# A change to a kernel

A Trainium2 kernel in raw Bass. Each change is traced through the code before it is run; then its result is given, and at the end why.

## The inputs

The reference program's inputs, by name, type and shape:

~~~text
L0_attn_x: float32 [8, 1024, 256]
L0_attn_w_qkva: float32 [768, 256]
L0_attn_gamma: float32 [256]
L0_ffn_router_w: float32 [256, 8]
L0_ffn_w0_kernel: float32 [8, 256, 1368]
L0_ffn_w1_kernel: float32 [8, 256, 1368]
L0_ffn_wo_kernel: float32 [8, 1368, 256]
~~~

## The kernel

This version passes the check below. Parts that the changes do not touch are left out, as marked.

~~~python
from contextlib import ExitStack
import numpy as np
import concourse.bass as bass
from concourse import mybir
F32 = mybir.dt.float32
F32R = mybir.dt.float32r
BF16 = mybir.dt.bfloat16
I32 = mybir.dt.int32
ALU = mybir.AluOpType
ACT = mybir.ActivationFunctionType
AXX = mybir.AxisListType.X
P = 128
# ... lines 13 to 18 left out
class Turn:
    def __init__(self, value):
        self.value = value
    def plus(self, n):
        return Turn(self.value + n)
    @property
    def parity(self):
        return self.value % 2
def wait(eng, sem, turn, per, more):
    if turn.value * per + more > 0:
        eng.wait_ge(sem, turn.value * per + more)
class Chain:
    def __init__(self, eng, sem, per):
        self.eng, self.sem, self.per = eng, sem, per
# ... lines 33 to 42 left out
def build(nc, x_in, w_qkva, gamma_in, router_in, w0_in, w1_in, wo_in, out):
    G, S, D = x_in.shape
    E, _, H = w0_in.shape
    CAP = (2 * S // E + 3) // 4 * 4
    KD = D // P
    TILES = S // P
    HT = TILES // 2
    T = HT * P
    NCH = 3 * D // P
# ... lines 52 to 58 left out
    FJ = T // P
    NTOK = G * S
    UCOL = 2 * KD * P
    WCOL = UCOL + D
    STAGES = 4
    XSLOTS = 3
    XG = TILES * D
# ... lines 66 to 69 left out
    x2_rows = [nc.dram_tensor(f"x2_rows{t}", [2 * S + 1, D], F32, kind="Internal").ap() for t in range(FT)]
    out_rows = out.rearrange("g s c -> (g s) c")
    with ExitStack() as ctx:
        def sb(name, shape, dt=F32):
            return ctx.enter_context(nc.sbuf_tensor(name, shape, dt))
        def sem(name):
            return ctx.enter_context(nc.semaphore(name))
        xring = sb("xring", [P, XSLOTS * XG])
        rows2 = sb("rows2", [P, 2, FJ, D])
        rows = sb("rows", [P, 2, TILES, D])
        sb("lead", [P, LEAD])
        xn = sb("xn", [P, HT, D])
        def ahead(name):
# ... lines 83 to 86 left out
        xThi = ahead("xThi")
        xTlo = ahead("xTlo")
        wThi = sb("wThi", [P, KD, 3 * D], F32R)
        wTlo = sb("wTlo", [P, KD, 3 * D], F32R)
# ... lines 91 to 96 left out
        wo = sb("wo", [P, HC, 2, D], F32R)
# ... lines 98 to 100 left out
        ident = sb("ident", [P, P])
        before = sb("before", [P, P], BF16)
# ... lines 103 to 105 left out
        halves = sb("halves", [P, 2, HT])
# ... lines 107 to 111 left out
        mv1 = sb("mv1", [P, 2, HT, 2])
        ve1 = sb("ve1", [P, 2, HT])
        sc1 = sb("sc1", [P, 2, 2, HT])
        nb1 = sb("nb1", [P, 2, 2, HT])
# ... lines 116 to 135 left out
        part = sb("part", [P, FJ, D])
# ... lines 137 to 141 left out
        zero = sb("zero", [P, D // P])
        wraw = rows[:, 0].rearrange("p j c -> p (j c)")[:, 0:NCH * D].rearrange("p (c d) -> p c d", c=NCH)
        ysb = xring[:, 0:2 * FJ * D].rearrange("p (b j c) -> p b j c", b=2, j=FJ)
        gel = sig
        hf = y[:, 0]
        bank = [ctx.enter_context(nc.psum_tensor(f"bank{i}", [P, 512], F32)) for i in range(8)]
        tA = bank[0:2]
        pa, pkv, pq = bank[2], bank[3], bank[4]
        tC = bank[5:7]
        lg = bank[7][:, 0:TILES * E]
        cum = bank[7][:, 128:128 + 2 * (TILES + 1) * E].rearrange("p (k t e) -> p k t e", k=2, e=E)
        tot = cum[:, 0, TILES, :]
        tr = bank[0]
        yb = [bank[4], bank[1], bank[5], bank[7]]
        def in_drain(e, t):
            return e == 0 and t < 2
        KEPT = range(5, HC)
        SPARE = {5: 0, 6: 1, 7: 2}
        assert (HC, KEPT[-1], UCOL) == (11, 10, T)
        def final(e, t):
            return e == E - 1 and t == FT - 1
        def h_high(e, t, hc):
            if final(e, t) and hc in SPARE:
                return whi[:, SPARE[hc], :]
            return hhi[:, hc % 3, :]
        def h_low(e, t, hc):
# ... lines 168 to 173 stand in the diff
            return bank[3]
        def y_half(e, t, j):
            if in_drain(e, t):
                return yb[j // 2][:, (j % 2) * D:(j % 2 + 1) * D]
            return yb[j][:, 0:D]
        def bank_user(e, t, hc):
            c = HC * t + hc
            return c - 1 if in_drain(e, t) or (e, t, hc) == (0, 2, 0) else c - 2
        x_loaded = [sem(f"x_loaded{h}") for h in range(2)]
        consts_loaded = sem("consts_loaded")
        wq_loaded = sem("wq_loaded")
        consts_made = sem("consts_made")
        fill_made = sem("fill_made")
# ... lines 187 to 192 stand in the diff
        consts_raw = sem("consts_raw")
        stats_chain1 = sem("stats_chain1")
        stats_chain2 = sem("stats_chain2")
        choose_chain = sem("choose_chain")
        place_chain = sem("place_chain")
        gate_chain = sem("gate_chain")
        stats1 = sem("stats1")
        pow1 = sem("pow1")
        fac1 = sem("fac1")
        norm1 = sem("norm1")
        t1 = sem("t1")
        split_hi = sem("split_hi")
        split_lo = sem("split_lo")
        a_done = sem("a_done")
        kv_done = sem("kv_done")
        q_done = sem("q_done")
# ... lines 209 to 252 left out
        def xslot(g, h, j, n=1):
            at = (g.value % XSLOTS) * XG + (h * HT + j) * D
            return xring[:, bass.ds(at, n * D)]
        def pipeline(stage_fn):
            for i in range(-2, G):
                stage_fn(Turn(i))
        before_last, last_group = Turn(G - 2), Turn(G - 1)
        SCATTERED = 16 * 2 * HT
        def wait_scattered(eng, g, h):
            if g.value >= 2:
                eng.wait_ge(scattered[h][g.parity], SCATTERED * (g.value // 2))
        def live(i, ahead):
            return 0 <= i.value + ahead < G
# ... lines 266 to 268 left out
        def weight_loads(sync, e, hc):
# ... lines 270 to 272 left out
            for k, w in enumerate((w0_in, w1_in)):
# ... lines 274 to 287 left out
        def _(sync):
            def ring_half(g, h):
                at = (g.value % XSLOTS) * XG + h * HT * D
                return xring[:, bass.ds(at, HT * D)].rearrange("p (j c) -> p j c", j=HT)
            def load_x(g, h):
                if g.value >= XSLOTS:
# ... lines 294 to 296 left out
                sync.dma_start(
                    ring_half(g, h),
                    x_in[bass.ds(g.value, 1), h * T:(h + 1) * T, :].rearrange("o (j p) c -> p (o j) c", p=P),
                ).then_inc(x_loaded[h], 16)
            def store_x1(g, h):
                wait(sync, x1_done, g, 2, h + 1)
                wait(sync, x1_stored[h], g, 16, 0)
                sync.dma_start(
                    out[bass.ds(g.value, 1), h * T:(h + 1) * T, :].rearrange("o (j p) c -> p (o j) c", p=P),
# ... lines 306 to 311 left out
            def store_x2(g, h):
                wait(sync, norm2, g, 2, h + 1)
                wait(sync, x2_stored[h], g, 16, 0)
                at = g.parity * S + h * T
                sync.dma_start(x2_rows[g.value // 2][at:at + T, :].rearrange("(j p) c -> p j c", p=P),
                               rows[:, g.parity, h * HT:(h + 1) * HT, :]).then_inc(x2_stored[h], 16)
# ... lines 318 to 324 left out
            load_x(Turn(0), 0)
            sync.dma_start(wraw, w_qkva.rearrange("(c p) d -> p c d", p=P)).then_inc(wq_loaded, 16)
            sync.dma_start(gamma[:, :], gamma_in.rearrange("(k p) -> p k", p=P),
                           allow_slow_non_contiguous=True).then_inc(consts_loaded, 16)
            load_x(Turn(0), 1)
            sync.dma_start(router[:, :, :], router_in.rearrange("(k p) e -> p k e", p=P)).then_inc(consts_loaded, 16)
            load_x(Turn(1), 0)
            load_x(Turn(1), 1)
            for hc in range(STAGES):
                weight_loads(sync, 0, hc)
            load_x(Turn(2), 0)
            load_x(Turn(2), 1)
            sync.wait_ge(fill_made, 1)
            empty_slots()
            def step(i):
                for h in range(2):
                    store_x1(i.plus(-1), h)
                    store_x2(i.plus(-1), h)
                    if i.value + 2 < G:
# ... lines 344 to 355 left out
            step(Turn(1))
            first_weights(5, 7)
            step(Turn(2))
            first_weights(7, 9)
            step(Turn(3))
            first_weights(9, 11)
            step(Turn(4))
            load_records(0, 0)
            step(Turn(5))
            step(Turn(6))
            load_records(0, 1)
            step(Turn(G - 1))
            step(Turn(G))
# ... lines 369 to 371 left out
            def expert(e, last):
                for t in range(FT):
                    if e > 0 and t == 0:
                        load_records(e, FT - 1)
                    elif t > 0 and not last:
# ... lines 377 to 383 left out
        def _(pool):
            pool.sem_inc(rows_free, FREE_ROWS)
            pool.memset(ident[:, :], 0.0).then_inc(consts_raw, 1)
            pool.memset(before[:, :], 1.0).then_inc(consts_raw, 1)
            pool.wait_ge(consts_raw, 2)
            pool.affine_select(out=ident[:, :], in_=ident[:, :], compare_op=ALU.not_equal, fill=1.0, base=0,
# ... lines 390 to 392 left out
            pool.memset(halves[:, :, :], -0.5)
            pool.memset(ones[:, :], 1.0)
            pool.memset(records[:, :, :, :], 0.0).then_inc(consts_raw, 1)
            pool.memset(zero[:, :], 0.0)
            pool.memset(fill[:, :, :, :], 0.0).then_inc(consts_raw, 1)
            pool.wait_ge(consts_raw, 4)
            pool.iota(fill[:, :, :, SRC].bitcast(I32), pattern=[[0, 2], [0, FJ]], base=2 * S, channel_multiplier=0)
            pool.iota(records[:, :, :, SRC].bitcast(I32), pattern=[[S, 2], [P, TILES]], base=0, channel_multiplier=1)
            pool.iota(fill[:, 0, :, TOK].bitcast(I32), pattern=[[1, FJ]], base=NTOK - T, channel_multiplier=FJ)
            pool.iota(fill[:, 1, :, TOK].bitcast(I32), pattern=[[1, FJ]], base=0,
                      channel_multiplier=FJ).then_inc(fill_made, 1)
            pool.iota(rank[:, :], pattern=[[-1, E]], base=E, channel_multiplier=0,
                      allow_small_or_imprecise_dtypes=True)
            pool.iota(dump[:, :, :].rearrange("p g t -> p (g t)"), pattern=[[P, 4 * TILES]], base=NSLOT, channel_multiplier=1,
                      allow_small_or_imprecise_dtypes=True)
            pool.iota(tokid[:, :], pattern=[[P, TILES]], base=0, channel_multiplier=1,
                      allow_small_or_imprecise_dtypes=True)
# ... lines 410 to 421 stand in the diff
                wait(pool, stats2, g, 2, h + 1)
                pool.tensor_tensor(sc2[:, h, :], ve2[:, h, :], halves[:, 0, :], ALU.pow).then_inc(pow2, 1)
            def landed(n):
                g, t = divmod(n, TILES)
                pool.wait_ge(scattered[t // HT][g % 2], SCATTERED * (g // 2) + 16 * 2 * (t % HT + 1))
            def scatter(a, b):
                for n in range(a, b):
                    g, t = Turn(n // TILES), n % TILES
                    if n == 0:
                        pool.wait_ge(emptied, 16 * 2 * FT)
                    elif (n - a) % 2 == 0:
                        landed(n - 1)
                    if t == 0:
                        wait(pool, routed, g, 1, 1)
                    for k in range(2):
                        pool.indirect_dma_start(
                            slots[:, :], bass.IndirectOffsetOnAxis(sloti[:, g.parity, k, t:t + 1], 0),
                            records[:, g.parity, t, :], None).then_inc(scattered[t // HT][g.parity], 16)
# ... lines 440 to 452 left out
            def step(i):
                A, C = (live(i, n) for n in (1, -1))
                n = FIRST + PER_STEP * (i.value - 3)
                if i.value == -2:
# ... lines 457 to 459 left out
                if A:
                    powers1(i.plus(1))
                if i.value == G - 1:
# ... lines 463 to 471 left out
                elif i.value == 2:
# ... lines 473 to 486 left out
            def expert(e, last):
                for t in range(FT):
                    if t + 2 < FT:
                        gather(e, t + 2)
                    elif not last:
# ... lines 492 to 494 left out
                    for j in range(FJ):
                        pool.wait_ge(y_read, FT * FJ * e + FJ * t + j + 1 + FJ)
                        idx = slot_records[:, t, j, TOK:TOK + 1].bitcast(I32)
                        pool.indirect_dma_start(out_rows, bass.IndirectOffsetOnAxis(idx, 0),
                                                ysb[:, t % 2, j, :], None, compute_op=ALU.add).then_inc(added, 16)
                    pool.wait_ge(added, 16 * FJ * FT * e + 16 * FJ * (t + 1))
                    pool.sem_inc(rows_free, 1)
                    if (e, t) == (0, 0):
                        scatter(TILES * (G - 1), TILES * G)
            experts(pool, expert)
        @block.scalar
        def _(act):
            act.sem_inc(y_read, FJ)
            act.wait_ge(consts_made, 1)
            act.activation(nb2[:, 0, 0:1], halves[:, 0, 0:1], ACT.Sigmoid)
            def sigmoid(g, h, ch):
# ... lines 511 to 524 stand in the diff
                    act.wait_ge(consts_loaded, 32)
                wait(act, t1, g, 2, h + 1)
                for k in range(KD):
                    act.activation(xThi[:, h, k, :], tA[k][:, :], ACT.Copy, scale=gamma[:, k:k + 1]).then_inc(split_hi, 1)
            def normalise2(g, h):
                wait(act, fac2, g, 2, h + 1)
                wait(act, x2_stored[h], g, 16, -16)
                wait(act, t2, g, 2, h - 3)
                for j in range(HT):
                    last = act.activation(rows[:, g.parity, h * HT + j, :], xslot(g, h, j), ACT.Identity,
                                          bias=nb2[:, h, j:j + 1], scale=sc2[:, h, j:j + 1])
                last.then_inc(norm2, 1)
            def read_t2(g, h):
                wait(act, t2, g, 2, h + 1)
                wait(act, logits, g, 2, h)
                for k in range(KD):
                    act.activation(x2nT[:, k, :], tC[k][:, :], ACT.Copy).then_inc(x2nT_done, 1)
# ... lines 542 to 553 stand in the diff
                act.activation(wo[:, hc, 0, :], stage[:, hc % STAGES, UCOL:WCOL], ACT.Copy).then_inc(w_hi0, 1)
            def prepare(e, t, k):
                act.wait_ge(ft, KD * FT * e + KD * t + k + 1)
                act.activation(xThi[:, t % 2, k, :], tr[:, :], ACT.Copy).then_inc(fx_hi, 1)
            def step(i):
                A, B, C, Dg = live(i, 1), live(i, 0), live(i, -1), live(i, -2)
# ... lines 560 to 572 stand in the diff
                if B:
                    sigmoid(i, 0, 1)
                if C:
                    normalise2(i.plus(-1), 0)
                if A:
                    normalise1(i.plus(1), 0)
                if B:
                    sigmoid(i, 1, 0)
                if A:
                    split1(i.plus(1), 0)
                if i.value == G - 1:
                    wait(act, q_done, i, 4, 2)
                    prepare(0, 0, 0)
                if C:
                    read_t2(i.plus(-1), 0)
                    normalise2(i.plus(-1), 1)
                if B:
                    sigmoid(i, 1, 1)
                if i.value == G - 1:
# ... lines 592 to 594 left out
                if A:
# ... lines 596 to 613 left out
            def next_weights(e, hc):
                staged(act, e + 1, hc)
                act.wait_ge(down, HC * FT * e + HC * (FT - 1) + hc + 1 + FREE_DOWN)
                act.activation(whi[:, hc, :], stage[:, hc % STAGES, 0:UCOL], ACT.Copy)
                act.activation(wo[:, hc, 0, :], stage[:, hc % STAGES, UCOL:WCOL], ACT.Copy).then_inc(w_hi, 1)
            def expert(e, last):
                for t in range(FT):
                    fetch = t == FT - 1 and not last
                    for hc in range(HC):
# ... lines 623 to 633 left out
                        act.activation(h_high(e, t, hc)[0:n, :], hf[0:n, hc % 2, :], ACT.Copy).then_inc(h_hi, 1)
                        if hc in PREPARE and (t < FT - 1 or not last):
                            prepare(*(e, t + 1) if t < FT - 1 else (e + 1, 0), PREPARE.index(hc))
# ... lines 637 to 649 left out
                    for j in range(FJ):
                        if final(e, t):
                            act.wait_ge(final_rows, j + 1)
                        elif j == FJ - 1:
# ... lines 654 to 657 left out
                        if in_drain(e, t) or final(e, t):
                            if j == FJ // 2 and not final(e, t):
                                act.wait_ge(down, HC * FT * e + HC * (t + 1) + FREE_DOWN)
                            act.activation(ysb[:, t % 2, j, :], y_half(e, t, j), ACT.Copy,
                                           scale=gslot[:, t % 2, j:j + 1]).then_inc(y_read, 1)
                        else:
                            act.activation(part[:, j, :], yb[j][:, D:2 * D], ACT.Copy,
# ... lines 665 to 667 left out
        def _(dve):
            dve.sem_inc(w_split, HC)
            dve.sem_inc(mul_done, FREE_MUL)
            in_stats1 = Chain(dve, stats_chain1, 4)
            in_stats2 = Chain(dve, stats_chain2, 4)
            in_gate = Chain(dve, gate_chain, FT + 1)
            MIN_VAR = LN_EPS * NORM_MIN ** 2 / D
            def statistics1(g, h, a=0, b=HT):
                wait(dve, x_loaded[h], g, 16, 16)
                for j in range(a, b):
                    last = dve.bn_stats(st1[:, h, j, :], xslot(g, h, j))
                if b == HT:
                    last.then_inc(stats_chain1, 1)
            def spread1(g, h):
                wait(dve, stats_chain1, g, 4, 2 * h + 1)
                for j in range(HT):
                    last = dve.bn_aggr(mv1[:, h, j, :], st1[:, h, j, :])
                last.then_inc(stats_chain1, 1)
            def variance1(g):
# ... lines 687 to 702 stand in the diff
                                         in1=xThi[:, h, k, :].bitcast(F32), op0=ALU.mult,
                                         op1=ALU.subtract).then_inc(split_lo, 1)
            def scan(g, h, ch):
                n = 2 * h + ch + 1
                wait(dve, sig_done, g, 4, n)
                wait(dve, kv_done, g, 4, n)
                dve.tensor_tensor_scan(y[:, h, ch, :], sig[:, ch, :], pkv[:, :],
                                       0.0 if h == 0 else y[:, 0, ch, T - 1:T], ALU.mult, ALU.add).then_inc(scan_done, 1)
            def outputs(g, h, ch):
                n = 2 * h + ch + 1
                wait(dve, scan_done, g, 4, n)
                wait(dve, q_done, g, 4, n)
                wait(dve, back, g, 2, h - 1)
                dve.tensor_tensor(z[:, h, ch, :], pq[:, :], y[:, h, ch, :], ALU.mult).then_inc(z_done, 1)
            def residual(g, h, m):
                wait(dve, back, g, 2, h + 1)
# ... lines 719 to 736 left out
            def factors2(g, h):
                wait(dve, pow2, g, 2, h + 1)
                dve.scalar_tensor_tensor(out=nb2[:, h, :], in0=mv2[:, h, :, 0], scalar=-1.0, in1=sc2[:, h, :],
                                         op0=ALU.mult, op1=ALU.mult).then_inc(fac2, 1)
# ... lines 741 to 750 left out
            def choice(g, n):
# ... lines 752 to 754 left out
                elif n == 2:
# ... lines 756 to 760 left out
                elif n == 1:
                    dve.tensor_tensor(dl[:, :, :], lg3, over_experts(mx[:, :]), ALU.subtract).then_inc(shifted, 1)
                elif n == 2:
                    dve.reduce_sum(sm[:, :], ex[:, :, :], AXX).then_inc(choose_chain, 1)
                elif n == 3:
                    dve.reciprocal(rs[:, :], sm[:, :]).then_inc(choose_chain, 1)
                elif n == 4:
                    dve.tensor_tensor(raw[:, :, :], ex[:, :, :], over_experts(rs[:, :]), ALU.mult).then_inc(choose_chain, 1)
                elif n in (5, 11):
                    dve.reduce_max(gate[:, k, :], p[:, :, :], AXX).then_inc(choose_chain, 1)
                elif n in (6, 12):
                    dve.tensor_tensor(eq[:, :, :], p[:, :, :], over_experts(gate[:, k, :]),
                                      ALU.is_equal).then_inc(choose_chain, 1)
                elif n in (7, 13):
                    dve.tensor_tensor(dl[:, :, :], eq[:, :, :], ranks, ALU.mult).then_inc(choose_chain, 1)
                elif n in (8, 14):
                    dve.reduce_max(top[:, k, :], dl[:, :, :], AXX).then_inc(choose_chain, 1)
                elif n == 9:
                    dve.tensor_tensor(first_mask, dl[:, :, :], over_experts(top[:, 0, :]),
                                      ALU.is_equal).then_inc(choose_chain, 1)
                elif n == 10:
                    dve.scalar_tensor_tensor(out=flat(ex[:, :, :]), in0=flat(first_mask), scalar=0.0,
                                             in1=flat(raw[:, :, :]), op0=ALU.is_equal,
                                             op1=ALU.mult).then_inc(choose_chain, 1)
# ... lines 785 to 790 left out
            def placing(g, n):
                row = records[:, g.parity]
# ... lines 793 to 796 left out
                elif n == 1:
                    dve.tensor_tensor(pos[:, 0, :, :], cum[:, 0, 0:TILES, :], first_mask, ALU.mult)
                elif n == 2:
# ... lines 800 to 803 left out
                elif n == 3:
                    wait(dve, cum_read, g, 1, 1)
                    dve.tensor_tensor(pos[:, 1, :, :], pos[:, 1, :, :], second_mask, ALU.mult).then_inc(place_chain, 1)
                elif n == 4:
# ... lines 808 to 810 left out
                elif n == 5:
# ... lines 812 to 814 left out
                    dve.scalar_tensor_tensor(out=row_gates, in0=psel[:, :, :], scalar=float(CAP), in1=gate[:, :, :],
                                             op0=ALU.is_lt, op1=ALU.mult).then_inc(place_chain, 1)
                elif n == 6:
                    dve.scalar_tensor_tensor(out=slotf[:, :, :], in0=top[:, :, :], scalar=-float(ESLOTS),
                                             in1=psel[:, :, :], op0=ALU.mult, op1=ALU.add).then_inc(place_chain, 1)
                elif n == 7:
                    wait(dve, place_chain, g, 7, 5)
                    dve.scalar_tensor_tensor(out=slotf[:, :, :].rearrange("p k t -> p (k t)"),
                                             in0=slotf[:, :, :].rearrange("p k t -> p (k t)"),
                                             scalar=float(E * ESLOTS + g.value * CAP), in1=dump[:, g.parity],
                                             op0=ALU.add, op1=ALU.subtract).then_inc(place_chain, 1)
                elif n == 8:
                    wait(dve, place_chain, g, 7, 6)
                    dve.scalar_tensor_tensor(out=slotf[:, :, :], in0=row_gates, scalar=0.0, in1=slotf[:, :, :],
                                             op0=ALU.not_equal, op1=ALU.mult).then_inc(place_chain, 1)
                elif n == 9:
                    wait(dve, place_chain, g, 7, 7)
                    dve.tensor_tensor(sloti[:, g.parity].rearrange("p k t -> p (k t)"),
                                      slotf[:, :, :].rearrange("p k t -> p (k t)"), dump[:, g.parity], ALU.add)
                elif n == 10:
                    dve.tensor_scalar(row[:, :, EX1], top[:, 0, :], -1.0, float(E), ALU.mult, ALU.add)
# ... lines 836 to 847 stand in the diff
                dve.scalar_tensor_tensor(out=gsel[:, 0, :], in0=record[:, :, EX1], scalar=expert_no[:, :],
                                         in1=record[:, :, GT1], op0=ALU.is_equal, op1=ALU.mult)
                in_gate.begin(Turn(e), t)
                in_gate.link(dve.scalar_tensor_tensor(out=gsel[:, 1, :], in0=record[:, :, EX1],
                                                      scalar=expert_no[:, :], in1=record[:, :, GT2],
                                                      op0=ALU.not_equal, op1=ALU.mult))
                dve.tensor_tensor(gslot[:, t % 2, :], gsel[:, 0, :], gsel[:, 1, :], ALU.add).then_inc(gate_done, 1)
            def prepare(e, t, k):
                p = t % 2
                dve.wait_ge(fx_hi, KD * FT * e + KD * t + k + 1)
                dve.tensor_tensor(xTlo[:, p, k, :], tr[:, :], xThi[:, p, k, :].bitcast(F32),
                                  ALU.subtract).then_inc(fx_lo, 1)
            def first_weights(hc):
                dve.wait_ge(w_hi0, hc + 1)
                dve.tensor_tensor(wlo[:, hc, :], stage[:, hc % STAGES, 0:UCOL], whi[:, hc, :].bitcast(F32),
                                   ALU.subtract)
                dve.tensor_tensor(wo[:, hc, 1, :], stage[:, hc % STAGES, UCOL:WCOL], wo[:, hc, 0, :].bitcast(F32),
                                   ALU.subtract).then_inc(w_split0, 1)
# ... lines 866 to 890 stand in the diff
                if C:
                    for j in range(HT):
                        statistics2(back1, 0, j)
                    spread2(back1, 0)
                    variance2(back1, 0)
                if Dg:
                    choose(back2, 0, 2)
                scan(i, 0, 0)
                if i.value == G - 1:
# ... lines 900 to 906 stand in the diff
                if Dg:
                    choose(back2, 2, 3)
                split1(i, 1, 0)
                if Dg:
                    choose(back2, 3, 4)
                split1(i, 1, 1)
                if Dg:
                    choose(back2, 4, 5)
                scan(i, 0, 1)
# ... lines 916 to 921 stand in the diff
                    residual(back1, 1, 0)
                if Dg:
                    choose(back2, 7, 8)
                if C:
                    residual(back1, 1, 1)
                if Dg:
                    choose(back2, 8, 9)
                for j in range(HT):
                    if C:
                        statistics2(back1, 1, j)
                    if Dg:
                        choose(back2, 9 + j, 10 + j)
                if C:
                    spread2(back1, 1)
                if Dg:
                    choose(back2, 13, 14)
                if C:
                    variance2(back1, 1)
                if Dg:
                    choose(back2, 14, 16)
                scan(i, 1, 0)
# ... lines 943 to 948 stand in the diff
                    place(back2, 4, 5)
                if A:
                    split1(ahead, 0, 0)
                if Dg:
                    place(back2, 5, 7)
                if A:
                    split1(ahead, 0, 1)
                if i.value == G - 1:
                    gates(0, 0)
                    prepare(0, 0, 0)
                if Dg:
                    place(back2, 7, 8)
                if S:
                    statistics1(first, 0, 0, 2)
                if Dg:
                    place(back2, 8, 9)
                if S:
                    statistics1(first, 0, 2, HT)
                if Dg:
                    place(back2, 9, 12)
                if S:
                    spread1(first, 0)
                scan(i, 1, 1)
                for hc in first_chunks.get(i.value - 1, ()):
                    first_weights(hc)
                if i.value == G - 1:
# ... lines 975 to 977 left out
            for i in range(G):
                step(Turn(i))
# ... lines 980 to 1030 left out
            def rows_out(e, t):
                dve.wait_ge(rows_free, FT * e + t + 1)
                for j in range(FJ):
                    dve.wait_ge(part_done, FJ * (FT * e + t - 2) + j + 1)
                    dve.scalar_tensor_tensor(out=ysb[:, t % 2, j, :], in0=y_half(e, t, j),
                                             scalar=gslot[:, t % 2, j:j + 1], in1=part[:, j, :],
                                             op0=ALU.mult, op1=ALU.add).then_inc(y_read, 1)
            def next_weights(e, hc):
                dve.wait_ge(w_hi, HC * e + hc + 1)
                dve.tensor_tensor(wlo[:, hc, :], stage[:, hc % STAGES, 0:UCOL], whi[:, hc, :].bitcast(F32),
                                  ALU.subtract)
                dve.tensor_tensor(wo[:, hc, 1, :], stage[:, hc % STAGES, UCOL:WCOL], wo[:, hc, 0, :].bitcast(F32),
                                  ALU.subtract).then_inc(w_split, 1)
            def expert(e, last):
                for t in range(FT):
                    fetch = t == FT - 1 and not last
                    for hc in range(HC):
# ... lines 1048 to 1051 left out
                        dve.tensor_tensor(hf[0:n, hc % 2, :], up_value(e, t, hc)[0:n, :], gel[0:n, hc % 2, :],
                                          ALU.mult).then_inc(mul_done, 1)
                        dve.wait_ge(h_hi, HC * FT * e + c + 1)
                        dve.tensor_tensor(h_low(e, t, hc)[0:n, :], hf[0:n, hc % 2, :], h_high(e, t, hc)[0:n, :].bitcast(F32),
                                          ALU.subtract).then_inc(h_lo, 1)
# ... lines 1057 to 1059 left out
                            gates(e, t + 1)
                        elif hc == PREPARE[0] and not last:
                            in_gate.begin(Turn(e), FT)
                            in_gate.link(dve.tensor_scalar(expert_no[:, :], expert_no[:, :], 1.0, None, ALU.add))
                            gates(e + 1, 0)
                        if hc in PREPARE and (t < FT - 1 or not last):
                            prepare(*(e, t + 1) if t < FT - 1 else (e + 1, 0), PREPARE.index(hc))
                        if fetch and hc >= 3:
                            next_weights(e, hc - 3)
                        if e > 0 and t == 0 and hc < 3:
                            next_weights(e - 1, HC - 3 + hc)
                    if not (in_drain(e, t) or final(e, t)):
                        rows_out(e, t)
            experts(dve, expert)
        @block.tensor
        def _(pe):
# ... lines 1076 to 1091 stand in the diff
                    wait(pe, sig_done, g, 4, n)
                    project(pa, 2, h, ch).then_inc(a_done, 1)
                elif part == "kv":
                    wait(pe, scan_done, g, 4, n)
                    project(pkv, 1, h, ch).then_inc(kv_done, 1)
                else:
                    wait(pe, z_done, g, 4, n)
                    project(pq, 0, h, ch).then_inc(q_done, 1)
# ... lines 1100 to 1115 stand in the diff
            def transpose_back(g, h):
                wait(pe, z_done, g, 4, 2 * h + 2)
                if h == 0:
                    wait(pe, x2nT_done, g, 4, 0)
                else:
                    wait(pe, x1_done, g, 2, 1)
                for j in range(HT):
                    for k in range(KD):
                        at = (j % 2) * D + k * P
                        last = pe.transpose(tC[j // 2][:, at:at + P], z[:, h, k, j * P:(j + 1) * P], ident[:, :])
                last.then_inc(back, 1)
            def transpose2(g, h):
                wait(pe, norm2, g, 2, h + 1)
                if h == 0:
                    wait(pe, x1_done, g, 2, 2)
                else:
                    wait(pe, x2nT_done, g, 4, 2)
                for j in range(HT):
                    for k in range(KD):
                        last = pe.transpose(tC[k][:, j * P:(j + 1) * P], rows[:, g.parity, h * HT + j, k * P:(k + 1) * P], ident[:, :])
                last.then_inc(t2, 1)
            def route(g, h):
                wait(pe, x2nT_done, g, 4, 2 * h + 2)
                if (g.value, h) == (0, 0):
                    pe.wait_ge(consts_loaded, 32)
                wait(pe, cum_read, g, 1, 0)
                for j in range(HT):
                    for k in range(KD):
                        at = (h * HT + j) * E
                        last = pe.matmul(lg[:, at:at + E], x2nT[:, k, j * P:(j + 1) * P], router[:, k, :],
                                         start=k == 0, stop=k == KD - 1)
                last.then_inc(logits, 1)
            def count(g):
                wait(pe, masks, g, 1, 1)
                pe.matmul(cum, before[:, :], mask[:, :, :, :], start=True, stop=False)
                for t in range(TILES):
                    rest = TILES - t
                    last = pe.matmul(cum[:, :, t + 1:TILES + 1, :], ones[:, :],
                                     mask[:, :, t:t + 1, :].to_broadcast([P, 2, rest, E]),
# ... lines 1155 to 1165 stand in the diff
                    pe.wait_ge(rows_loaded[p], 16 * FJ * (FT // 2 * e + t // 2 + 1))
                else:
                    pe.wait_ge(fx_lo, KD * FT * e + KD * t + k)
                for j in range(FJ):
                    last = pe.transpose(tr[:, j * P:(j + 1) * P], rows2[:, p, j, k * P:(k + 1) * P], ident[:, :])
                last.then_inc(ft, 1)
            def step(i):
# ... lines 1173 to 1179 stand in the diff
                    return
# ... lines 1181 to 1191 stand in the diff
                third(i, 0, 1, "kv")
                third(i, 0, 1, "q")
                third(i, 1, 0, "a")
                third(i, 1, 0, "kv")
                if A:
                    transpose1(i.plus(1), 0)
                if i.value == G - 1:
                    wait(pe, split_lo, i, 4, 4)
                    prepare(0, 0, 0)
                third(i, 1, 0, "q")
                if C:
                    transpose2(i.plus(-1), 0)
                if Dg:
                    count(i.plus(-2))
                third(i, 1, 1, "a")
                if C:
                    route(i.plus(-1), 0)
                third(i, 1, 1, "kv")
                if i.value == G - 1:
# ... lines 1211 to 1234 left out
            def up_chunk(e, t, hc):
# ... lines 1236 to 1247 left out
                for m, (wp, xp) in enumerate(PARTS):
                    for k in range(KD):
                        at = k * P
                        last = pe.matmul(lines(up_gate(e, t, hc)[:, :]), (whi, wlo)[wp][:, hc, at:at + P],
                                         lines((xThi, xTlo)[xp][:, t % 2, k, :]),
# ... lines 1253 to 1258 left out
                for m, (wp, xp) in enumerate(PARTS):
                    for k in range(KD):
                        at = (KD + k) * P
                        last = pe.matmul(lines(up_value(e, t, hc)[:, :]), (whi, wlo)[wp][:, hc, at:at + P],
                                         lines((xThi, xTlo)[xp][:, t % 2, k, :]),
# ... lines 1264 to 1292 left out
            def down_rows():
# ... lines 1294 to 1300 left out
                for j, chunks in enumerate((KEPT[-1:], KEPT[3:], KEPT, KEPT)):
# ... lines 1302 to 1304 left out
            def expert(e, last):
                for t in range(FT):
                    for hc in range(HC):
                        up_chunk(e, t, hc)
                        if hc in PREPARE and (t < FT - 1 or not last):
                            prepare(*(e, t + 1) if t < FT - 1 else (e + 1, 0), PREPARE.index(hc))
# ... lines 1311 to 1338 left out
~~~

## The check

Each version is built for the chip and then run in the instruction-level simulator with its race detector on. The run must end, and the outputs must be finite and agree with the reference within bounds. A version can fail by a data race, a semaphore race, a deadlock, NaN or inf, wrong values, a read of memory that it has not written, or a refusal by the build. The simulator fills memory that was never written with NaN and refuses most reads of bytes that still belong to an earlier tile.

## Change 1, to the kernel above

~~~diff
--- before.py
+++ after.py
@@ -168,6 +168,11 @@
             if final(e, t) and hc in SPARE:
                 return wlo[:, SPARE[hc], :]
             return hlo[:, hc % 3, :]
+        WQ_ORDER = (1, 2, 0)
+        def wq_raw(n):
+            return (bank[5], bank[6], bank[4])[n][:, :].rearrange("p (k c) -> p k c", k=KD)
+        def wq_part(w, n):
+            return w[:, :, WQ_ORDER[n] * D:(WQ_ORDER[n] + 1) * D]
         def up_gate(e, t, hc):
             return bank[2] if (HC * t + hc) % 2 == 0 or in_drain(e, t) else bank[6]
         def up_value(e, t, hc):
@@ -187,6 +192,8 @@
         emptied = sem("emptied")
         x2_stored = [sem(f"x2_stored{h}") for h in range(2)]
         records_loaded = [sem(f"records_loaded{t}") for t in range(FT)]
+        norm_first = sem("norm_first")
+        wq_first = sem("wq_first")
         wq_t = sem("wq_t")
         wq_hi = sem("wq_hi")
         wq_lo = sem("wq_lo")
@@ -410,12 +417,13 @@
             pool.memset(mask[:, :, TILES, :], 0.0)
             pool.memset(expert_no[:, :], 0.0).then_inc(consts_made, 1)
             def powers1(g):
-                if g.value == 0:
+                if g.value < 2:
                     for h in range(2):
-                        pool.wait_ge(stats1, h + 1)
-                        pool.tensor_tensor(sc1[:, 0, h, :], ve1[:, h, :], halves[:, h, :], ALU.pow).then_inc(pow1, 1)
+                        pool.wait_ge(stats1, 2 * g.value + h + 1)
+                        pool.tensor_tensor(sc1[:, g.parity, h, :], ve1[:, h, :], halves[:, h, :],
+                                           ALU.pow).then_inc(pow1, 1)
                     return
-                wait(pool, stats1, g, 1, 2)
+                wait(pool, stats1, g, 1, 3)
                 flat = [a.rearrange("p h j -> p (h j)") for a in (sc1[:, g.parity], ve1[:, :, :], halves[:, :, :])]
                 pool.tensor_tensor(flat[0], flat[1], flat[2], ALU.pow).then_inc(pow1, 1)
             def powers2(g, h):
@@ -511,14 +519,16 @@
                 wait(act, a_done, g, 4, 2 * h + ch + 1)
                 act.activation(sig[:, ch, :], pa[:, :], ACT.Sigmoid).then_inc(sig_done, 1)
             def normalise1(g, h):
-                if g.value == 0:
-                    act.wait_ge(fac1, h + 1)
+                if g.value < 2:
+                    act.wait_ge(fac1, 2 * g.value + h + 1)
                 else:
-                    wait(act, fac1, g, 1, 2)
+                    wait(act, fac1, g, 1, 3)
                 wait(act, t1, g, 2, h)
                 for j in range(HT):
                     last = act.activation(xn[:, j, :], xslot(g, h, j), ACT.Identity,
                                           bias=nb1[:, g.parity, h, j:j + 1], scale=sc1[:, g.parity, h, j:j + 1])
+                    if (g.value, h, j) == (0, 0, 1):
+                        last.then_inc(norm_first, 1)
                 last.then_inc(norm1, 1)
             def split1(g, h):
                 if g.value == 0:
@@ -542,12 +552,9 @@
             def exponent(g):
                 wait(act, shifted, g, 1, 1)
                 act.activation(ex[:, :, :], dl[:, :, :], ACT.Exp).then_inc(exps, 1)
-            def projection_weights():
-                act.wait_ge(wq_t, 1)
-                for k in range(KD):
-                    for a, b in ((0, 512), (512, NCH * P)):
-                        act.activation(wThi[:, k, a:b], bank[2 + 2 * k + a // 512][:, 0:b - a],
-                                       ACT.Copy).then_inc(wq_hi, 1)
+            def projection_weights(n):
+                act.wait_ge(wq_t, n + 1)
+                act.activation(wq_part(wThi, n), wq_raw(n), ACT.Copy).then_inc(wq_hi, 1)
             def first_weights(hc):
                 staged(act, 0, hc)
                 act.activation(whi[:, hc, :], stage[:, hc % STAGES, 0:UCOL], ACT.Copy)
@@ -560,13 +567,16 @@
                 first = first_chunks.get(i.value, ())
                 if i.value == -1:
                     normalise1(Turn(0), 0)
-                    projection_weights()
+                    projection_weights(1)
                     split1(Turn(0), 0)
+                    projection_weights(2)
                     normalise1(Turn(0), 1)
+                    sigmoid(Turn(0), 0, 0)
                     first_weights(0)
                     return
                 if B:
                     split1(i, 1)
+                if B and i.value > 0:
                     sigmoid(i, 0, 0)
                 if Dg:
                     exponent(i.plus(-2))
@@ -687,16 +697,16 @@
                 wait(dve, stats_chain1, g, 4, 4)
                 dve.tensor_scalar(ve1[:, :, :], mv1[:, :, :, 1], MIN_VAR, None, ALU.max).then_inc(stats1, 1)
             def factors1(g):
-                wait(dve, pow1, g, 1, 2)
+                wait(dve, pow1, g, 1, 3)
                 dve.scalar_tensor_tensor(out=nb1[:, g.parity], in0=mv1[:, :, :, 0], scalar=-1.0, in1=sc1[:, g.parity],
                                          op0=ALU.mult, op1=ALU.mult).then_inc(fac1, 1)
-            def variance_first(h):
-                dve.wait_ge(stats_chain1, 2 * h + 2)
+            def variance_half(g, h):
+                dve.wait_ge(stats_chain1, 4 * g.value + 2 * h + 2)
                 dve.tensor_scalar(ve1[:, h, :], mv1[:, h, :, 1], MIN_VAR, None, ALU.max).then_inc(stats1, 1)
-            def factors_first(h):
-                dve.wait_ge(pow1, h + 1)
-                dve.scalar_tensor_tensor(out=nb1[:, 0, h, :], in0=mv1[:, h, :, 0], scalar=-1.0, in1=sc1[:, 0, h, :],
-                                         op0=ALU.mult, op1=ALU.mult).then_inc(fac1, 1)
+            def factors_half(g, h):
+                dve.wait_ge(pow1, 2 * g.value + h + 1)
+                dve.scalar_tensor_tensor(out=nb1[:, g.parity, h, :], in0=mv1[:, h, :, 0], scalar=-1.0,
+                                         in1=sc1[:, g.parity, h, :], op0=ALU.mult, op1=ALU.mult).then_inc(fac1, 1)
             def split1(g, h, k):
                 wait(dve, split_hi, g, 4, 2 * h + k + 1)
                 dve.scalar_tensor_tensor(out=xTlo[:, h, k, :], in0=tA[k][:, :], scalar=gamma[:, k:k + 1],
@@ -836,12 +846,15 @@
                 else:
                     dve.tensor_scalar(row[:, :, TOK].bitcast(I32), tokid[:, :], float(g.value * S), None,
                                       ALU.add).then_inc(routed, 1)
-            def projection_weights():
-                for k in range(KD):
-                    for m, (a, b) in enumerate(((0, 512), (512, NCH * P))):
-                        dve.wait_ge(wq_hi, 2 * k + m + 1)
-                        dve.tensor_tensor(wTlo[:, k, a:b], bank[2 + 2 * k + m][:, 0:b - a],
-                                          wThi[:, k, a:b].bitcast(F32), ALU.subtract).then_inc(wq_lo, 1)
+            def projection_weights(n):
+                if n == 0:
+                    dve.wait_ge(wq_t, 1)
+                    dve.tensor_copy(wq_part(wThi, 0), wq_raw(0)).then_inc(wq_first, 1)
+                    dve.wait_ge(wq_first, 1)
+                else:
+                    dve.wait_ge(wq_hi, n)
+                dve.tensor_tensor(wq_part(wTlo, n), wq_raw(n), wq_part(wThi, n).bitcast(F32),
+                                  ALU.subtract).then_inc(wq_lo, 1)
             def gates(e, t):
                 dve.wait_ge(records_loaded[t], 16 * (e + 1))
                 record = slot_records[:, t]
@@ -866,25 +879,28 @@
             def first_steps():
                 statistics1(Turn(0), 0)
                 spread1(Turn(0), 0)
-                variance_first(0)
-                factors_first(0)
+                variance_half(Turn(0), 0)
+                factors_half(Turn(0), 0)
+                projection_weights(0)
                 statistics1(Turn(0), 1)
                 spread1(Turn(0), 1)
-                variance_first(1)
-                projection_weights()
-                factors_first(1)
+                variance_half(Turn(0), 1)
                 dve.wait_ge(consts_loaded, 32)
                 for k in range(KD):
                     split1(Turn(0), 0, k)
+                factors_half(Turn(0), 1)
+                projection_weights(1)
+                projection_weights(2)
                 statistics1(Turn(1), 0)
                 spread1(Turn(1), 0)
+                variance_half(Turn(1), 0)
             def step(i):
                 S, A, B, C, Dg = (live(i, n) for n in (2, 1, 0, -1, -2))
                 first, ahead, back1, back2 = i.plus(2), i.plus(1), i.plus(-1), i.plus(-2)
                 if C:
                     residual(back1, 0, 0)
                     residual(back1, 0, 1)
-                if A:
+                if A and i.value > 0:
                     statistics1(ahead, 1)
                     spread1(ahead, 1)
                     variance1(ahead)
@@ -900,7 +916,9 @@
                     outputs(i, 0, 0)
                 if C:
                     factors2(back1, 0)
-                if A:
+                if i.value == 0:
+                    factors_half(ahead, 0)
+                elif A:
                     factors1(ahead)
                 if i.value < G - 1:
                     outputs(i, 0, 0)
@@ -916,6 +934,10 @@
                 if Dg:
                     choose(back2, 5, 6)
                 outputs(i, 0, 1)
+                if i.value == 0:
+                    statistics1(ahead, 1)
+                    spread1(ahead, 1)
+                    variance_half(ahead, 1)
                 if Dg:
                     choose(back2, 6, 7)
                 if C:
@@ -943,6 +965,8 @@
                 if Dg:
                     place(back2, 0, 4)
                 outputs(i, 1, 0)
+                if i.value == 0:
+                    factors_half(ahead, 1)
                 if C:
                     factors2(back1, 1)
                 if Dg:
@@ -1076,16 +1100,16 @@
             pe.sem_inc(down, FREE_DOWN)
             pe.wait_ge(consts_made, 1)
             PARTS = ((0, 0), (0, 1), (1, 0))
+            PROJECTED = ((0, 0), (1, 0), (0, 1))
             def third(g, h, ch, part):
                 n = 2 * h + ch
+                if (g.value, n) == (0, 0):
+                    pe.wait_ge(wq_lo, ("kv", "a", "q").index(part) + 1)
                 if (g.value, n, part) == (0, 0, "kv"):
-                    pe.wait_ge(wq_hi, 2 * KD)
-                    pe.wait_ge(wq_lo, 2)
                     pe.wait_ge(split_hi, 2)
-                    project(pkv, 1, 0, 0, (0, 1))
-                    pe.wait_ge(wq_lo, 2 * KD)
+                    project(pkv, 1, 0, 0, (0, 2))
                     pe.wait_ge(split_lo, 2)
-                    project(pkv, 1, 0, 0, (1, 3)).then_inc(kv_done, 1)
+                    project(pkv, 1, 0, 0, (2, 3)).then_inc(kv_done, 1)
                     return
                 wait(pe, split_lo, g, 4, 2 * h + 2)
                 if part == "a":
@@ -1100,16 +1124,21 @@
             def project(dst, which, h, ch, parts=(0, 3)):
                 cols = slice((which * KD + ch) * P, (which * KD + ch + 1) * P)
                 for m in range(*parts):
-                    wp, xp = PARTS[m]
+                    wp, xp = PROJECTED[m]
                     for k in range(KD):
                         last = pe.matmul(lines(dst[:, :]), (wThi, wTlo)[wp][:, k, cols],
                                          lines((xThi, xTlo)[xp][:, h, k, :]),
                                          start=m == 0 and k == 0, stop=m == 2 and k == KD - 1)
                 return last
             def transpose1(g, h):
-                wait(pe, norm1, g, 2, h + 1)
+                if (g.value, h) == (0, 0):
+                    pe.wait_ge(norm_first, 1)
+                else:
+                    wait(pe, norm1, g, 2, h + 1)
                 wait(pe, split_lo, g, 4, 2 * h)
                 for j in range(HT):
+                    if (g.value, h, j) == (0, 0, 2):
+                        pe.wait_ge(norm1, 1)
                     for k in range(KD):
                         last = pe.transpose(tA[k][:, j * P:(j + 1) * P], xn[:, j, k * P:(k + 1) * P], ident[:, :])
                 last.then_inc(t1, 1)
@@ -1155,11 +1184,12 @@
                                      start=False, stop=t == TILES - 1)
                 last.then_inc(counted, 1)
             pe.wait_ge(wq_loaded, 16)
-            for k in range(KD):
-                for c in range(NCH):
-                    last = pe.transpose(bank[2 + 2 * k + c // 4][:, (c % 4) * P:(c % 4 + 1) * P],
-                                        wraw[:, c, k * P:(k + 1) * P], ident[:, :])
-            last.then_inc(wq_t, 1)
+            for n in range(3):
+                for k in range(KD):
+                    for c in range(KD):
+                        last = pe.transpose(wq_raw(n)[:, k, c * P:(c + 1) * P],
+                                            wraw[:, KD * WQ_ORDER[n] + c, k * P:(k + 1) * P], ident[:, :])
+                last.then_inc(wq_t, 1)
             def prepare(e, t, k):
                 p = t % 2
                 if k == 0:
@@ -1173,7 +1203,7 @@
                 A, B, C, Dg = live(i, 1), live(i, 0), live(i, -1), live(i, -2)
                 if i.value == -1:
                     transpose1(Turn(0), 0)
-                    for n in range(12):
+                    for n in range(10):
                         pe.transpose(bank[7][:, 0:P], ident[:, :], ident[:, :])
                     return
                 if not B:
@@ -1181,11 +1211,14 @@
                 if C:
                     transpose_back(i.plus(-1), 0)
                 third(i, 0, 0, "kv")
-                transpose1(i, 1)
+                if i.value > 0:
+                    transpose1(i, 1)
                 third(i, 0, 0, "a")
                 if Dg:
                     route(i.plus(-2), 1)
                 third(i, 0, 0, "q")
+                if i.value == 0:
+                    transpose1(i, 1)
                 third(i, 0, 1, "a")
                 if C:
                     transpose_back(i.plus(-1), 1)
~~~

### Trace

1. The hunks in order.
 - New helpers: `WQ_ORDER = (1, 2, 0)`; `wq_raw(n)` on banks 5, 6, 4; `wq_part` slices of `wThi`/`wTlo`.
 - New semaphores `norm_first` and `wq_first`.
 - Pool `powers1`: halves for groups 0 and 1, offset 3 afterwards.
 - ACT: `normalise1` waits and the `norm_first` increment; `projection_weights(n)`; step -1 reordered, with `sigmoid(Turn(0), 0, 0)` moved into it.
 - DVE: `variance_half`, `factors_half`, `projection_weights(n)`, `first_steps`, step 0 moves.
 - PE: `third` waits, the `PROJECTED` order, `transpose1` split, weight transposes by thirds, 10 warm-up transposes, `transpose1(0, 1)` moved behind "q".

2. Shapes. `assert (HC, KEPT[-1], UCOL) == (11, 10, T)` and `UCOL = 2 * KD * P`, `T = HT * P` give HT = 2·KD. With `tA`, `tC` and the `(k c)` split of a 512-column bank, KD = 2, D = 256, T = 512, HT = 4, NCH = 6. `wq_raw(n)` is [128, 2, 256], one 2 KiB bank. `wq_part(w, n)` is [128, 2, 256] of [128, 2, 768]. For n = 0 the transposes take `wraw[:, 2 + c, k*P:...]` into `[:, k, c*P:...]`, and the part is columns 256..511. `project(pkv, 1, ...)` reads columns (2 + ch)·128, the same block. n = 1 gives chunks 4, 5 and columns 512..767 for "a"; n = 2 gives chunks 0, 1 and columns 0..255 for "q". The layout agrees.

3. Could a bank still be read when PE reuses it? `pq` is bank 4, raw third 2. ACT reads it, then DVE after `dve.wait_ge(wq_hi, 2)`, then increments `wq_lo` to 3. PE's "q" waits `wq_lo` 3 before its first matmul there. Banks 5 and 6 are next written by `transpose_back(0, 0)` in step 1, later on PE than that wait. `pa` and `pkv`, banks 2 and 3, no longer hold raw weights. During loading, ACT reads bank 6 after `wq_t` 2 and DVE follows `wq_hi` 1; bank 5 is touched only by PE, then DVE. The Trainium skill's PSUM page forbids two engines on one bank and quadrant together; each pair here has a semaphore between.

4. Who writes every operand of the first projection? For kv, `wThi` part 0 comes from DVE `tensor_copy`, an allowed VectorE read of PSUM into SBUF in a 4-byte dtype. The same-engine read after it is guarded by `.then_inc(wq_first, 1)` and `dve.wait_ge(wq_first, 1)`; the VectorE page says a same-engine read after write needs such a wait. Then `wq_lo` 1 covers both parts. PE runs m = 0, 1, pairs (0,0) and (1,0), both on `xThi`, after `split_hi` 2; m = 2 is (0,1), on `xTlo`, after `split_lo` 2. `start` falls on m = 0 and `stop` on m = 2. For "a" and "q", `wq_lo` 2 and 3 follow `wq_hi` 1 and 2, so the ACT writes of `wThi` are covered too. Whether the high part is rounded to F32R by DVE as it is by ACT: the Trainium skill does not say. Either way hi plus lo is formed by subtraction from the written value; a small doubt remains.

5. The early transpose. Does `norm_first` cover enough of `xn`? It is incremented at (0, 0, 1), on the second activation of `normalise1(0, 0)` in ScalarE's strict FIFO. PE reads j = 0, 1, then `pe.wait_ge(norm1, 1)` stands at j = 2. With HT = 4, j = 1 is not the last, so `norm1` attaches to a different instruction. `normalise1(0, 1)` overwrites `xn` only after `t1` 1. Closed.

6. Statistics counts.
 - `stats_chain1`: group 0 ends at 4; stats(1, 0) 5, spread 6, and `variance_half(1, 0)` waits 4 + 0 + 2 = 6. In step 0, stats(1, 1) 7, spread 8, wait 8. Then statistics1(2, 0) makes 9, and its spread waits 8 + 1 = 9.
 - `stats1`: 1, 2, 3, 4, then 5 for group 2. Pool waits 1, 2, 3, 4, then 2 + 3 = 5.
 - `pow1` and `fac1` follow the same numbering; `factors1(2)` waits 5 and `normalise1(2, ·)` waits 5. The last group waits G + 2, and the total is 4 + (G − 2) = G + 2.

7. Reuse of `ve1` and `mv1`. `variance_half(1, 0)` overwrites `ve1[:, 0]` after DVE has waited `pow1` 1; `variance_half(1, 1)` follows the wait for `pow1` 2. `variance1(2)` follows waits for 3 and 4. Does `spread1(2, 0)` at the end of step 0 destroy `mv1[:, 0]` before use? `factors_half(ahead, 0)` and `factors_half(ahead, 1)` both stand earlier on DVE than the `statistics1(2, 0)` that makes `stats_chain1` 9, for which `spread1(2, 0)` waits. `sc1` and `nb1` go by parity, so group 1 uses slot 1 while group 0 is read. The `wraw` bytes are `rows[:, 0]`; ACT passes `wq_t` 3 before any `normalise2`.

8. Deadlock at the start. PE transposes the weights, then the first half. DVE reaches `projection_weights(0)` after `factors_half(0, 0)`, which feeds `normalise1(0, 0)`. ACT then does third 1 (`wq_t` 2), split (`t1` 1), third 2 (`wq_t` 3), then `normalise1(0, 1)` (`fac1` 2). DVE's `split1` needs only `split_hi` 1, 2; then `factors_half(0, 1)` gives `fac1` 2. PE's kv needs `split_lo` 2; "a" needs `wq_lo` 2; both stand ahead of anything depending on "a". ACT's `sigmoid(0, 0, 0)` waits `a_done` 1, which needs nothing after it on ACT. PE "q" needs `wq_lo` 3, then `transpose1(0, 1)` needs `norm1` 2, issued on ACT before that sigmoid. No cycle.

9. Step 0. DVE `scan(0, 0, 0)` needs `sig_done` 1 and `kv_done` 1, both available. `factors_half(1, 0)` needs `pow1` 3 from `stats1` 3, made in `first_steps`; Pool serves h = 0 before waiting for `stats1` 4, so no circle forms. `outputs(0, 0, 0)` precedes `split1(0, 1, ·)`, whose `split_hi` 3 comes from ACT's `split1(0, 1)` after `t1` 2. PE's second-chunk "q" needs `z_done` 1, which is available. `transpose1(1, 0)` on PE needs `norm1` 3, from `fac1` 3. `factors_half(1, 1)` follows `outputs(0, 1, 0)`, needing `q_done` 3; PE reaches that without `norm1` 4. The call of `normalise1(1, 1)` is left out, but this factor precedes `scan(0, 1, 1)` on DVE.

10. Moved sigmoid: step 0 skips it under `if B and i.value > 0`, so each `sig_done` count occurs once. The old `wq_lo` total of 4 becomes 3; all printed waits ask for at most 3.

11. Forecast. No fault follows from the printed lines. The riskiest new access is PE's first "q" write into bank 4, which held raw weights; `pe.wait_ge(wq_lo, ("kv", "a", "q").index(part) + 1)`, 3 there, closes it. The expected result is a pass, with slight doubt over F32R rounding and unseen lines.

Verdict before the run: it passes the check (chance of passing: 87 in 100).

### Result

The version passed the check. It also gave the right result on a Trainium2 chip.

## Why change 1 passed

A near version failed with a data race:

~~~text
RaceCondition: Single-core race (core 0)
READ(wThi) without proper synchronization with prior op WRITE(wThi) which is DVE instruction #11, but this READ is only synchronized with DVE instructions through #9.
Prior Instruction I-5143 : DVE TensorCopy wait:S[wq_t]>=1 out=[dt.float32r@wThi_set+256:[[1536, 128], [768, 2], [1, 256]]] in=[dt.float32@bank5_set:[[512, 128], [1, 512]]] 
Current Instruction I-5144 : DVE TensorTensor out=[dt.float32r@wTlo_set+256:[[1536, 128], [768, 2], [1, 256]]] in=[dt.float32@bank5_set:[[512, 128], [1, 512]], dt.float32@wThi_set+256:[[1536, 128], [768, 2], [1, 256]]] op=AluOpType.subtract  update:S[wq_lo]++1
~~~

From that version to this one:

~~~diff
--- before.py
+++ after.py
@@ -194,4 +194,5 @@
         records_loaded = [sem(f"records_loaded{t}") for t in range(FT)]
         norm_first = sem("norm_first")
+        wq_first = sem("wq_first")
         wq_t = sem("wq_t")
         wq_hi = sem("wq_hi")
@@ -849,5 +850,6 @@
                 if n == 0:
                     dve.wait_ge(wq_t, 1)
-                    dve.tensor_copy(wq_part(wThi, 0), wq_raw(0))
+                    dve.tensor_copy(wq_part(wThi, 0), wq_raw(0)).then_inc(wq_first, 1)
+                    dve.wait_ge(wq_first, 1)
                 else:
                     dve.wait_ge(wq_hi, n)
~~~

The easiest place to break is part 0 of the projection weights. Parts 1 and 2 are still written to `wThi` by ScalarE and handed to VectorE through `wq_hi`. Part 0 is now copied by VectorE, and VectorE's next instruction reads that copy back from `wThi`. The lines that keep it right are `.then_inc(wq_first, 1)` on the copy and `dve.wait_ge(wq_first, 1)` before the subtraction.

The near version lacked both. Its message names exactly this pair: I-5143, the TensorCopy that writes `wThi` from bank 5 after `wq_t`, and I-5144, the TensorTensor that reads it. I-5143 is DVE instruction #11, while the read was synchronized only through #9.

The deciding rule is in the message and on the Trainium skill's VectorE page: program order on VectorE does not make a read after a write safe, and the DRAIN is no visibility fence. That page measured a stale tail on trn2 for a copy of the previous op's output. The near version on a chip: not run.

With the wait, `wq_lo` 1 also orders PE's first projection behind both the copy and the subtraction. The raw banks are closed too: PE's first "q" write to bank 4 waits for `wq_lo` 3, after ScalarE and VectorE have read it.

The trace in hindsight. The forecast was right. Step 4 decided it: it quotes `.then_inc(wq_first, 1)` and `dve.wait_ge(wq_first, 1)` as the guard of the same-engine read, the very lines the near version lacked. Step 11 named the bank 4 reuse as the riskiest access instead; its closing wait, `wq_lo` 3, is correct. The doubt over F32R rounding by `tensor_copy` is settled as far as this check and the chip result go. Step 9 rested partly on the left-out call of `normalise1(1, 1)`; the pass shows that its order does not deadlock.

To carry over. When a change moves the producer of a buffer onto the engine that consumes it next, check that a wait for its completion or an explicit drain replaces the old cross-engine wait: on VectorE, program order does not protect the read.
